# A change to a kernel

A Trainium2 kernel in raw Bass. Each change is traced through the code before it is run; then its result is given, and at the end why.

## The inputs

From the reference program:

~~~python
kernel_name = 'mk_adaln_d1_jaxref_r8_cfa9b4'
~~~

The reference program's inputs, by name, type and shape:

~~~text
L0_attn_x: float32 [16, 256, 128]
L0_attn_w_qkv: float32 [128, 3072]
L0_attn_w_o: float32 [1024, 128]
L0_attn_log_p: float32 [16, 1, 1]
L0_attn_log_a: float32 [16, 1, 1]
L0_attn_w1: float32 [32, 32]
L0_attn_b1: float32 [32]
L0_attn_w2: float32 [32, 16]
L0_attn_b2: float32 [16]
L0_ffn_gate_w: float32 [8, 128]
L0_ffn_lb_bias: float32 [8]
L0_ffn_expert_gate_w: float32 [8, 64, 128]
L0_ffn_expert_up_w: float32 [8, 64, 128]
L0_ffn_expert_down_w: float32 [8, 128, 64]
L0_ffn_shared_gate_w: float32 [128, 128]
L0_ffn_shared_up_w: float32 [128, 128]
L0_ffn_shared_down_w: float32 [128, 128]
L0_c: float32 [16, 128]
L0_wmod: float32 [128, 768]
~~~

## The kernel

This version passes the check below. Parts that the changes do not touch are left out, as marked.

~~~python
import numpy as np
import concourse.bass as bass
from concourse import mybir
from contextlib import ExitStack
B, L, HID, H, D = 16, 256, 128, 16, 64
TT = L // 128
NT = B * TT
NPAIR = H // 2
E, I, TOPK = 8, 64, 2
HC = 2 * H
RI = 4
RP = 2 * RI
NP = L // RP
NB = 8
PPB = NP // NB
W = [32 * (k + 1) for k in range(NB)]
LEAD = RP * (PPB - 1)
SLACK = RP
SLOT = [w + SLACK for w in W]
CHUNKS = []
for k in range(NB):
    n = max(1, min(PPB, L // W[k]))
    for a in range(0, PPB, n):
        CHUNKS.append((k, a, n, W[k] if n > 1 else RP * (PPB * k + a + 1)))
NCH = len(CHUNKS)
NGRP = NP // 4 + NP // 8
SCALE = D ** -0.5
WS = 64.0
EPS_LN, EPS_TOP, FAR = 1e-5, 1e-8, -1e30
MODC, P_FREE = 13, 17
ROUTER_STEPS = 25
def row_pair_keys(p):
    return RP * (p + 1)
def shape_constants():
# ... lines 35 to 40 left out
    rope = np.concatenate([np.tile(cos, (2, 1)), np.tile(sin, (2, 1))], 1) / f(WS)
# ... lines 42 to 50 left out
    return {
# ... lines 52 to 54 left out
        "k_rank": np.tile(E - np.arange(E, dtype=f), (128, NT)).astype(f),
    }
def build(nc, a, out):
    f32, bf16, f16 = mybir.dt.float32, mybir.dt.bfloat16, mybir.dt.float16
    ALU, ACT, AX = mybir.AluOpType, mybir.ActivationFunctionType, mybir.AxisListType
    ds = bass.ds
    ctx = ExitStack()
    def sb(name, shape, dt=f32):
        return ctx.enter_context(nc.sbuf_tensor(name, shape, dt))
    def sem(name):
        return ctx.enter_context(nc.semaphore(name))
    def wait(eng, s, v):
        if not (isinstance(v, int) and v <= 0):
            eng.wait_ge(s, v)
    with ctx:
# ... lines 70 to 82 left out
        gcur, gb = sb("gcur", [128, 2 * HID]), sb("gb", [128, B, HID])
        xall = sb("xall", [128, NT + TT, HID])
        hT = sb("hT", [128, 2, B * L], f16)
        tmax, half = sb("tmax", [128, NT]), sb("half", [128, NT])
        xn, h32 = sb("xn", [128, TT, HID]), sb("h32", [128, L])
        hcur = sb("hcur", [128, 2, L], f16)
        x1 = sb("x1", [128, TT, HID])
        qT, kz = sb("qT", [128, 2, L]), sb("kz", [128, 2, 2, L])
        tmp = sb("tmp", [128, 4, 2 * L])
        V = sb("V", [128, TT, H * D])
        S0, S1 = sb("S0", [128, 2, H, 128], f16), sb("S1", [128, 2, H, L], f16)
        X = [sb(f"X{k}", [128, 2 * PPB * SLOT[k]], f16) for k in range(NB)]
        Hs = sb("Hs", [128, 2, 512])
# ... lines 96 to 98 left out
        OT = sb("OT", [128, 4, L])
        bna, bnc = sb("bna", [128, TT, 6]), sb("bnc", [128, TT, 6])
        st1, st2 = sb("st1", [128, 2, TT]), sb("st2", [128, 2, TT])
        rlog = sb("rlog", [128, NT * E])
        gw = sb("gw", [128, 2, E], f16)
        top1, top2 = sb("top1", [128, NT]), sb("top2", [128, NT])
        tot, wm = sb("tot", [128, 4 * E]), sb("wm", [128, 4])
        def flat(t):
            return t[:, :, :].rearrange("p a b -> p (a b)")
        PT1f, P0f, P1f, PT0f = flat(PT1), flat(P0), flat(P1), flat(PT0)
        wraw, gwraw = PT0f[:, 0:3 * H * D], P0f[:, 0:E]
        kdist, w1k, w1raw, selraw = P1f[:, 0:L + SLACK], P1f[:, 512:640], P1f[:, 640:768], P1f[:, 768:832]
        rraw = P1f[:, 2048:4096]
        NG = (E + 2) * I
        S1f = S1[:, :, :, :].rearrange("p s h l -> p (s h l)").bitcast(f32)
        wmod = S1f[:, 0:6 * HID]
        eraw = S1f[:, 2048:2048 + 2 * NG]
        ew = wrot[:, :, 0:2 * NG]
        wf = wqkv[:, :, :].rearrange("p s n -> p (s n)").bitcast(f32)
        dn = wf[:, 0:5 * HID].rearrange("p (m n) -> p m n", n=HID)
        lbb, ones, rank, pickraw = wf[:, 768:1024], wf[:, 1024:1152], wf[:, 1152:1408], wf[0:E, 1408:1920]
        rt = PT1f.rearrange("p (k n) -> p k n", n=NT * E)
        Vb = V[:, 1, :].bitcast(bf16)
        maskb, mcur, mT = Vb[:, 0:NT * E], Vb[:, 256:256 + 4 * E], Vb[0:E, 512:1024]
        pickb, identb = Vb[0:E, 1024:1536], Vb[:, 1536:1664]
        acts = P1f[:, 0:5 * 512].rearrange("p (m n) -> p m n", n=512)
        sil = P0f[:, 0:1024].rearrange("p (m n) -> p m n", n=512)
        res = P0f[:, 1024:2048].rearrange("p (m n) -> p m n", n=512)
        bank = [ctx.enter_context(nc.psum_tensor(f"bank{n}", [128, 512], f32)) for n in range(8)]
        four = [bank[n] for n in (0, 1, 4, 5)]
        other = [bank[n] for n in (2, 3, 6, 7)]
        s_in = [sem(f"s_in{n}") for n in range(6)]
        s_zero = sem("s_zero")
        s_w12 = sem("s_w12")
        s_act0, s_dve0, s_pe0 = sem("s_act0"), sem("s_dve0"), sem("s_pe0")
        s_hi, s_wl = sem("s_hi"), sem("s_wl")
        s_cb, s_gt, s_gd = sem("s_cb"), sem("s_gt"), sem("s_gd")
        s_bn, s_st, s_pw, s_xn = sem("s_bn"), sem("s_st"), sem("s_pw"), sem("s_xn")
        s_tr, s_md, s_hh, s_ht = sem("s_tr"), sem("s_md"), sem("s_hh"), sem("s_ht")
        s_hc = sem("s_hc")
        s_qk, s_rm, s_ra = sem("s_qk"), sem("s_rm"), sem("s_ra")
        s_sc, s_sh, s_l0, s_l1 = sem("s_sc"), sem("s_sh"), sem("s_l0"), sem("s_l1")
        s_x = [sem(f"s_rows{k}") for k in range(NB)]
        s_vp, s_v = sem("s_vp"), sem("s_v")
        s_h, s_g, s_l, s_m = sem("s_h"), sem("s_g"), sem("s_l"), sem("s_m")
        s_nm, s_e, s_rc, s_n = sem("s_nm"), sem("s_e"), sem("s_rc"), sem("s_n")
        s_t, s_td, s_ta = sem("s_t"), sem("s_td"), sem("s_ta")
        s_pv, s_o, s_yp, s_y, s_x1 = sem("s_pv"), sem("s_o"), sem("s_yp"), sem("s_y"), sem("s_x1")
        s_xs, s_b2, s_st2, s_pw2, s_xn2 = sem("s_xs"), sem("s_b2"), sem("s_st2"), sem("s_pw2"), sem("s_xn2")
        s_tr2, s_md2, s_hh2, s_hl2, s_rp, s_rl = (sem(n) for n in ("s_tr2", "s_md2", "s_hh2", "s_hl2", "s_rp", "s_rl"))
        s_ones = sem("s_ones")
        s_gs = sem("s_gs")
        s_seen = sem("s_seen")
        s_inm, s_ine = sem("s_inm"), sem("s_ine")
        s_eh, s_el = sem("s_eh"), sem("s_el")
        s_dr, s_al, s_tp, s_wm = sem("s_dr"), sem("s_al"), sem("s_tp"), sem("s_wm")
        s_mc, s_mtp, s_mt, s_mb = sem("s_mc"), sem("s_mtp"), sem("s_mt"), sem("s_mb")
        s_gp, s_up, s_si, s_a1, s_a2 = sem("s_gp"), sem("s_up"), sem("s_si"), sem("s_a1"), sem("s_a2")
        s_dp, s_r1, s_r2, s_out = sem("s_dp"), sem("s_r1"), sem("s_r2"), sem("s_out")
        def p_slot(p):
            return P0[:, p, :] if p < NP // 2 else P1[:, p - NP // 2, :]
        def pt_view(g):
            dst, q = (PT0, g) if g < NP // 4 else (PT1, g - NP // 4)
            return dst[:, :, 32 * q:32 * q + 32].rearrange("p h i -> p i h")
        def rows(t, n):
            return t.rearrange("p (a n) -> p a n", n=n)
        block = ctx.enter_context(nc.Block())
        FIRST = [min(c for c in range(NCH) if CHUNKS[c][0] == k) for k in range(NB)]
        NPROJ, NSC = 2 * NPAIR, 2 * NPAIR
        HG = NGRP // 2
        NORM_AT, MOD_AT, ROUTE_AT = 6, 9, 15
        FIRST_AT = 13
        @block.sync
        def _(sp):
            def x_rows(lo, hi):
                return a["x"][128 * lo:128 * hi, :].rearrange("(t p) n -> p t n", p=128)
            sp.dma_start(xall[:, 0:TT, :], x_rows(0, TT)).then_inc(s_in[5], 16)
            for dst, src in ((cT[:, 0, :], "cT"), (pac[:, 0:2], "pa"), (kdist, "k_dist"), (wmod, "wmod"),
                             (ident[:, :], "k_ident"), (selraw, "k_sel")):
                sp.dma_start(dst, a[src]).then_inc(s_in[0], 16)
            for dst, src in ((wraw, "wqkv"), (rraw, "wrot"), (rope[:, :], "k_rope")):
                sp.dma_start(dst, a[src]).then_inc(s_in[2], 16)
            sp.wait_ge(s_zero, 3)
            for i in range(RI):
                c = slice(HC * i, HC * (i + 1))
                for j in range(2):
                    sp.dma_start(w1raw[HC * i + H * j:HC * i + H * (j + 1), c], a["w1"][0:H, :]).then_inc(s_w12, 16)
                    sp.dma_start(w1k[64 * j + H * i:64 * j + H * (i + 1), c], a["w1"][H:HC, :]).then_inc(s_w12, 16)
                sp.dma_start(w2d[c, H * i:H * (i + 1)], a["w2"]).then_inc(s_w12, 16)
            for dst, src in ((logadd[:, :], "k_future"), (b1c[:, :], "b1"), (b2c[:, :], "b2")):
                sp.dma_start(dst, a[src]).then_inc(s_in[3], 16)
            sp.dma_start(wo[:, :, :], a["wo"].rearrange("(c p) n -> p c n", p=128)).then_inc(s_in[3], 16)
            sp.dma_start(gwraw, a["gwT"]).then_inc(s_in[4], 16)
            sp.dma_start(xall[:, TT:NT, :], x_rows(TT, NT)).then_inc(s_in[1], 16)
            def move_scores(b):
                sp.wait_ge(s_zero, 6 + NB)
                for k in range(NB):
                    src, it = (S0, 0) if k < NB // 2 else (S1, 1)
                    if k == 0:
                        wait(sp, s_l0, NPAIR * (b + 1))
                    if k == NB // 2:
                        wait(sp, s_l1, NPAIR * (b + 1))
                    for par in range(2):
                        for m in range(PPB):
                            row = 32 * (k % (NB // 2)) + RP * m + RI * par
                            at = (par * PPB + m) * SLOT[k] + LEAD - RP * m
                            sp.dma_start(X[k][:, at:at + W[k]], src[row:row + RI, :, :, 0:W[k]]).then_inc(s_x[k], 16)
            move_scores(0)
            with sp.Fori(1, B) as b:
                move_scores(b)
            sp.wait_ge(s_vp, 4 * B)
            for dst, src in ((lbb, "lbb"), (rank, "k_rank"), (pickraw, "k_pick"), (dn[:, 4, :], "sdT")):
                sp.dma_start(dst, a[src]).then_inc(s_inm, 16)
            sp.dma_start(dn[:, 0:4, :], a["edT"].rearrange("(m p) n -> p m n", p=128)).then_inc(s_inm, 16)
            for k in range(NB):
                sp.wait_ge(s_x[k], 16 * 2 * PPB * B)
            at = 0
            for src in ("egT", "sgT", "euT", "suT"):
                n = a[src].shape[1]
                sp.dma_start(eraw[:, at:at + n], a[src]).then_inc(s_ine, 16)
                at += n
            def store(g, u):
                sp.wait_ge(s_r2, g + u + 1)
                sp.dma_start(out[ds((g + u) * 512, 512), :].rearrange("(t p) n -> p t n", p=128),
                             rows(res[:, u, :], HID)).then_inc(s_out, 16)
            with sp.Fori(0, NT // 8) as r2:
                for u in range(2):
                    store(r2 * 2, u)
            sp.wait_ge(s_out, 16 * (NT // 4))
        @block.gpsimd
        def _(pool):
            def first_rstd(b):
                wait(pool, s_st, b + 1)
                pool.tensor_tensor(st1[:, 1, :], st1[:, 1, :], half[:, 0:TT], ALU.pow).then_inc(s_pw, 1)
            pool.memset(w1raw, 0.0).then_inc(s_zero, 1)
            pool.memset(w1k, 0.0).then_inc(s_zero, 1)
            pool.memset(w2d[:, :], 0.0).then_inc(s_zero, 1)
            pool.memset(half[:, :], -0.5).then_inc(s_zero, 1)
            pool.memset(kz[:, :, :, :], 0.0).then_inc(s_zero, 1)
            pool.memset(xall[:, NT:, :], 0.0).then_inc(s_zero, 1)
            for k in range(NB):
                pool.memset(X[k][:, :], 0.0).then_inc(s_zero, 1)
            pool.wait_ge(s_zero, 4)
            first_rstd(0)
            pool.wait_ge(s_dve0, P_FREE)
            pool.wait_ge(s_wl, 3)
            pool.memset(P0[:, :, :], 0.0).then_inc(s_zero, 1)
            pool.memset(P1[:, :, :], 0.0).then_inc(s_zero, 1)
            def rope_adds(b):
                for n in range(NPROJ):
                    c, u = n // 2, n // 2 % 2
                    wait(pool, s_rm, NPROJ * b + n + 1)
                    t = tmp[:, n % 4, :]
                    if n % 2 == 0:
                        if c >= 2 or not isinstance(b, int):
                            wait(pool, s_sc, NSC * b + 2 * max(c - 1, 0))
                        wait(pool, s_ra, 3 * NPAIR * b + 3 * c)
                        pool.tensor_tensor(qT[:, u, :], t[:, 0:L], t[:, L:2 * L], ALU.add).then_inc(s_ra, 1)
                    else:
                        for e in range(2):
                            r = slice(64 * e, 64 * e + 64)
                            wait(pool, s_ra, 3 * NPAIR * b + 3 * c + 1 + e)
                            pool.tensor_tensor(kz[r, u, e, :], t[r, 0:L], t[r, L:2 * L], ALU.add).then_inc(s_ra, 1)
            def second_norm(b):
                wait(pool, s_x1, b + 1)
                pool.tensor_copy(xall[:, ds(b * TT, TT), :], x1[:, :, :]).then_inc(s_xs, 1)
                wait(pool, s_st2, b + 1)
                pool.tensor_tensor(st2[:, 1, :], st2[:, 1, :], half[:, 0:TT], ALU.pow).then_inc(s_pw2, 1)
            rope_adds(0)
            first_rstd(1)
            with pool.Fori(1, B) as b:
                rope_adds(b)
                second_norm(b - 1)
                first_rstd(b + 1)
            second_norm(B - 1)
            pool.wait_ge(s_vp, 4 * B)
            pool.memset(ones, 1.0).then_inc(s_ones, 1)
        @block.scalar
        def _(act):
            act.wait_ge(s_in[0], 96)
            act.activation(cT[:, 1, :], cT[:, 0, :], ACT.Exp, scale=-1.0).then_inc(s_act0, 1)
            act.wait_ge(s_dve0, 1)
            act.activation(pac[:, 4:6], pac[:, 2:4], ACT.Exp, scale=-1.0).then_inc(s_act0, 1)
            act.wait_ge(s_act0, 2)
            act.activation(pac[:, 6:8], pac[:, 4:6], ACT.Ln, bias=1.0).then_inc(s_act0, 1)
            act.wait_ge(s_dve0, 5)
            act.activation(kdist, kdist, ACT.Ln, scale=pac[:, 9:10], bias=1.0).then_inc(s_act0, 1)
            act.wait_ge(s_in[2], 48)
            act.activation(wqkv[:, 0, :], wraw, ACT.Copy, scale=WS).then_inc(s_hi, 1)
            act.activation(wrot[:, 0, :], rraw, ACT.Copy, scale=WS).then_inc(s_hi, 1)
            act.wait_ge(s_in[4], 16)
            act.activation(gw[:, 0, :], gwraw, ACT.Copy, scale=WS).then_inc(s_hi, 1)
            def first_modulate(b):
                wait(act, s_tr, b + 1)
                if not isinstance(b, int) or b >= 2:
                    wait(act, s_ht, b - 1)
                act.activation(h32[:, :], bank[3][:, 0:L], ACT.Identity,
                               scale=modc[:, 1, ds(b, 1)], bias=modc[:, 0, ds(b, 1)]).then_inc(s_md, 1)
            act.wait_ge(s_dve0, MODC)
            first_modulate(0)
            def score_highs(b, c):
                wait(act, s_sc, NSC * b + 2 * c + 1)
                if c == 0:
                    for k in range(NB):
                        wait(act, s_x[k], 16 * 2 * PPB * b)
                act.activation(S0[:, 0, 2 * c:2 * c + 2, :], rows(bank[(2, 6)[c % 2]][:, 0:256], 128), ACT.Copy, scale=SCALE).then_inc(s_sh, 1)
                wait(act, s_sc, NSC * b + 2 * c + 2)
                act.activation(S1[:, 0, 2 * c:2 * c + 2, :], rows(bank[(3, 7)[c % 2]][:, :], L), ACT.Copy, scale=SCALE).then_inc(s_sh, 1)
            def exps(b, c):
                if c == 0:
                    wait(act, s_nm, b + 1)
                for p in range(4 * c, 4 * c + 4):
                    w = row_pair_keys(p)
                    act.activation(p_slot(p)[:, 0:w], p_slot(p)[:, 0:w], ACT.Exp, bias=mx[:, p:p + 1],
                                   accum_out=rs[:, p:p + 1]).then_inc(s_e, 1)
            def finish_attention(b):
                for g in range(1, NGRP, 2):
                    wait(act, s_t, NGRP * b + g + 1)
                    act.activation(pt_view(g), rows(four[g % 4][:, :], H), ACT.Copy).then_inc(s_ta, 1)
                for c in range(NPAIR):
                    if c >= 4:
                        wait(act, s_yp, NPAIR * b + c - 3)
                    wait(act, s_pv, NPAIR * b + c + 1)
                    act.activation(OT[:, c % 4, :], other[c % 4][:, 0:L], ACT.Copy).then_inc(s_o, 1)
            def second_modulate(b):
                wait(act, s_tr2, b + 1)
                act.activation(h32[:, :], bank[0][:, 0:L], ACT.Identity,
                               scale=modc[:, 3, ds(b, 1)], bias=modc[:, 2, ds(b, 1)]).then_inc(s_md2, 1)
            def mlp_side(b, norm):
                for n in range(4):
                    wait(act, s_vp, 4 * b + n + 1)
                    act.activation(V[:, n // 2, 512 * (n % 2):512 * (n % 2) + 512], bank[2 + n % 2][:, :], ACT.Copy, scale=1 / WS).then_inc(s_v, 1)
                for c, (k, m, n, w) in enumerate(CHUNKS):
                    N = 2 * n * w
                    if c >= 2:
                        wait(act, s_l, NCH * b + c - 1)
                    wait(act, s_h, NCH * b + c + 1)
                    act.activation(Hs[:, c % 2, 0:N], bank[4 + c % 2][:, 0:N], ACT.Gelu, bias=b1c[:, :], scale=1 / WS).then_inc(s_g, 1)
                    if norm and c == MOD_AT:
                        second_modulate(b - 1)
                    if c == FIRST_AT + 2:
                        first_modulate(b + 1)
            for c in range(NPAIR):
                score_highs(0, c)
            act.wait_ge(s_in[3], 64)
            mlp_side(0, False)
            with act.Fori(1, B) as b:
                exps(b - 1, 0)
                exps(b - 1, 1)
                for c in range(NPAIR):
                    score_highs(b, c)
                    if c + 2 < NPAIR:
                        exps(b - 1, c + 2)
                finish_attention(b - 1)
                mlp_side(b, True)
            for c in range(NPAIR):
                exps(B - 1, c)
            finish_attention(B - 1)
            second_modulate(B - 1)
            act.wait_ge(s_ine, 64)
            act.activation(ew[:, 0, :], eraw, ACT.Copy, scale=WS).then_inc(s_eh, 1)
            act.wait_ge(s_dr, 1)
            act.activation(rt[:, 1, :], rlog[:, :], ACT.Exp, scale=-1.0).then_inc(s_al, 1)
            def silus(g):
                for m in range(5):
                    if m >= 2 or not isinstance(g, int):
                        wait(act, s_a1, g * 5 + m - 1)
                    wait(act, s_gp, g * 5 + m + 1)
                    act.activation(sil[:, m % 2, :], bank[m % 2][:, :], ACT.Silu, scale=1 / WS).then_inc(s_si, 1)
            silus(0)
            with act.Fori(1, NT // 4) as g:
                silus(g)
        @block.vector
        def _(dve):
            count = [0]
            def step(ins):
                count[0] += 1
                ins.then_inc(s_dve0, 1)
                dve.wait_ge(s_dve0, count[0])
            dve.wait_ge(s_in[0], 96)
            step(dve.scalar_tensor_tensor(pac[:, 2:4], pac[:, 0:2], -1.0, pac[:, 0:2], ALU.mult, ALU.max))
            dve.wait_ge(s_act0, 1)
            step(dve.tensor_scalar(cT[:, 2, :], cT[:, 1, :], 1.0, None, ALU.add))
            step(dve.reciprocal(cT[:, 1, :], cT[:, 2, :]))
            step(dve.tensor_tensor(cT[:, 3, :], cT[:, 0, :], cT[:, 1, :], ALU.mult))
            dve.wait_ge(s_act0, 3)
            step(dve.scalar_tensor_tensor(pac[:, 8:10], pac[:, 0:2], 0.0, pac[:, 6:8], ALU.max, ALU.add))
            step(dve.tensor_scalar(pac[:, 10:11], pac[:, 8:9], -1.0, None, ALU.mult))
            step(dve.tensor_copy(identh[:, :], ident[:, :]))
            step(dve.tensor_copy(sel[:, :], selraw))
            def variances(st, mean_, var, s, at, n0):
                me, ve, mo, vo = (st[:, :, j] for j in (1, 2, 4, 5))
                k = [0]
                def part(ins):
                    k[0] += 1
                    ins.then_inc(s, 1)
                    wait(dve, s, at + n0 + k[0])
                part(dve.tensor_tensor(mean_, me, mo, ALU.add))
                part(dve.tensor_scalar(mean_, mean_, 0.5, None, ALU.mult))
                part(dve.tensor_tensor(me, me, mo, ALU.subtract))
                part(dve.scalar_tensor_tensor(me, me, 0.25, me, ALU.mult, ALU.mult))
                part(dve.tensor_tensor(ve, ve, vo, ALU.add))
                part(dve.scalar_tensor_tensor(ve, ve, 1.0 / HID, me, ALU.mult, ALU.add))
                return dve.tensor_scalar(var, ve, EPS_LN, None, ALU.add)
            def spread(b):
                dve.tensor_copy(cbc[:, :], cT[:, 3, ds(b, 1)].to_broadcast([128, 128])).then_inc(s_cb, 1)
            def gate(b):
                wait(dve, s_gt, b + 1)
                g = bank[2][:, 0:2 * HID]
                dve.tensor_scalar(h32[:, :], g, 0.0, 2.0, ALU.is_ge, ALU.mult).then_inc(s_gs, 1)
                dve.tensor_scalar(gcur[:, :], g, -1.0, 0.25, ALU.mult, ALU.max).then_inc(s_gs, 1)
                wait(dve, s_gs, 3 * b + 2)
                dve.tensor_tensor(gcur[:, :], gcur[:, :], g, ALU.max).then_inc(s_gs, 1)
                wait(dve, s_gs, 3 * b + 3)
                dve.scalar_tensor_tensor(gb[:, ds(b, 1), :].rearrange("p a n -> p (a n)"), h32[:, HID:], -1.0, gcur[:, HID:], ALU.add, ALU.mult)
                dve.scalar_tensor_tensor(gcur[:, 0:HID], h32[:, 0:HID], -1.0, gcur[:, 0:HID], ALU.add, ALU.mult).then_inc(s_gd, 1)
            def first_stats(b):
                for t in range(TT):
                    dve.bn_stats(bna[:, t, :], xall[:, ds(b * TT + t, 1), :].rearrange("p a n -> p (a n)")).then_inc(s_bn, 1)
                wait(dve, s_bn, 8 * b + 2)
                variances(bna, st1[:, 0, :], st1[:, 1, :], s_bn, 8 * b, 2).then_inc(s_st, 1)
            def first_rows(b):
                wait(dve, s_pw, b + 1)
                if not isinstance(b, int) or b >= 2:
                    wait(dve, s_tr2, b - 1)
                for t in range(TT):
                    ins = dve.tensor_scalar(xn[:, t, :], xall[:, ds(b * TT + t, 1), :].rearrange("p a n -> p (a n)"),
                                            st1[:, 0, t:t + 1], st1[:, 1, t:t + 1], ALU.subtract, ALU.mult)
                ins.then_inc(s_xn, 1)
            def first_parts(b):
                wait(dve, s_md, b + 1)
                dve.tensor_copy(hcur[:, 0, :], h32[:, :]).then_inc(s_hh, 1)
                wait(dve, s_hh, b + 1)
                dve.tensor_tensor(hcur[:, 1, :], h32[:, :], hcur[:, 0, :], ALU.subtract).then_inc(s_hc, 1)
# ... lines 433 to 454 left out
            dve.wait_ge(s_hi, 1)
            dve.scalar_tensor_tensor(wqkv[:, 1, :], wraw, WS, wqkv[:, 0, :], ALU.mult, ALU.subtract).then_inc(s_wl, 1)
            dve.wait_ge(s_hi, 2)
            dve.scalar_tensor_tensor(wrot[:, 1, :], rraw, WS, wrot[:, 0, :], ALU.mult, ALU.subtract).then_inc(s_wl, 1)
            dve.wait_ge(s_hi, 3)
            dve.scalar_tensor_tensor(gw[:, 1, :], gwraw, WS, gw[:, 0, :], ALU.mult, ALU.subtract).then_inc(s_wl, 1)
            first_parts(0)
            def proj_and_scores(b, soft):
                def products(c):
                    for n in (2 * c, 2 * c + 1):
                        if n >= 4 or not isinstance(b, int):
                            wait(dve, s_ra, 3 * NPAIR * b + 3 * (c - 2) + (1 if n % 2 == 0 else 3))
                        wait(dve, s_qk, NPROJ * b + n + 1)
                        dve.tensor_tensor(tmp[:, n % 4, :], four[n % 4][:, :], rope[:, :], ALU.mult).then_inc(s_rm, 1)
# ... lines 469 to 472 left out
                for c in range(NPAIR):
# ... lines 474 to 476 left out
                    dve.scalar_tensor_tensor(S0[:, 1, 2 * c:2 * c + 2, :], rows(bank[(2, 6)[c % 2]][:, 0:256], 128), SCALE,
                                             S0[:, 0, 2 * c:2 * c + 2, :], ALU.mult, ALU.subtract).then_inc(s_l0, 1)
                    wait(dve, s_sh, NSC * b + 2 * c + 2)
                    dve.scalar_tensor_tensor(S1[:, 1, 2 * c:2 * c + 2, :], rows(bank[(3, 7)[c % 2]][:, :], L), SCALE,
# ... lines 481 to 483 left out
            def normalise(b, c):
                wait(dve, s_e, NP * b + 4 * c + 4)
                dve.reciprocal(rr[:, 4 * c:4 * c + 4], rs[:, 4 * c:4 * c + 4]).then_inc(s_rc, 1)
                wait(dve, s_rc, NPAIR * b + c + 1)
                for p in range(4 * c, 4 * c + 4):
                    w = row_pair_keys(p)
                    ins = dve.tensor_scalar(p_slot(p)[:, 0:w], p_slot(p)[:, 0:w], rr[:, p:p + 1], None, ALU.mult)
                ins.then_inc(s_n, 1)
            def finish_attention(b):
                for g in range(0, NGRP, 2):
                    wait(dve, s_t, NGRP * b + g + 1)
                    dve.tensor_copy(pt_view(g), rows(four[g % 4][:, :], H)).then_inc(s_td, 1)
                wait(dve, s_yp, NPAIR * (b + 1))
                for t in range(TT):
                    ins = dve.tensor_tensor(xn[:, t, :], bank[t][:, 0:HID], gcur[:, 0:HID], ALU.mult)
                ins.then_inc(s_y, 1)
                wait(dve, s_y, b + 1)
                dve.tensor_tensor(x1[:, :, :], xall[:, ds(b * TT, TT), :], xn[:, :, :], ALU.add).then_inc(s_x1, 1)
                wait(dve, s_x1, b + 1)
                for t in range(TT):
# ... lines 504 to 506 left out
            def second_rows(b):
                wait(dve, s_pw2, b + 1)
                for t in range(TT):
                    ins = dve.tensor_scalar(xn[:, t, :], x1[:, t, :], st2[:, 0, t:t + 1], st2[:, 1, t:t + 1], ALU.subtract, ALU.mult)
                ins.then_inc(s_xn2, 1)
            def second_parts(b):
                wait(dve, s_md2, b + 1)
                dve.tensor_copy(hcur[:, 0, :], h32[:, :]).then_inc(s_hh2, 1)
                wait(dve, s_hh2, b + 1)
                dve.tensor_tensor(hcur[:, 1, :], h32[:, :], hcur[:, 0, :], ALU.subtract).then_inc(s_hl2, 1)
                wait(dve, s_hl2, b + 1)
                dve.tensor_copy(hT[:, :, ds(b * L, L)], hcur[:, :, :]).then_inc(s_ht, 1)
            def second_logits(b):
                wait(dve, s_rp, b + 1)
                dve.tensor_scalar(rlog[:, ds(b * TT * E, TT * E)], bank[1][:, 0:TT * E], 1 / WS, None, ALU.mult).then_inc(s_rl, 1)
            def maxima(b, norm):
                for c, (k, m, n, w) in enumerate(CHUNKS):
# ... lines 524 to 568 left out
            def rstep(ins):
                n_[0] += 1
                ins.then_inc(s_dr, 1)
                dve.wait_ge(s_dr, n_[0])
            def by_e(x):
                return x.rearrange("p (t e) -> p t e", e=E)
# ... lines 575 to 579 left out
            def top(of, dst, m):
                rstep(dve.tensor_reduce(m, by_e(of), AX.X, ALU.max))
                rstep(dve.tensor_tensor(by_e(eq), by_e(of), m.unsqueeze(2).to_broadcast([128, NT, E]), ALU.is_equal))
                rstep(dve.tensor_tensor(eq, eq, rank, ALU.mult))
                rstep(dve.tensor_reduce(tmax[:, :], by_e(eq), AX.X, ALU.max))
                rstep(dve.tensor_tensor(by_e(dst), by_e(eq), tmax[:, :].unsqueeze(2).to_broadcast([128, NT, E]), ALU.is_equal))
            m1, m2 = top1[:, :], top2[:, :]
            top(sc_, fi, m1)
            rstep(dve.scalar_tensor_tensor(s2_, fi, -4.0, sc_, ALU.mult, ALU.add))
            top(s2_, mk, m2)
            rstep(dve.tensor_tensor(mk, mk, fi, ALU.add))
            rstep(dve.tensor_copy(maskb, mk))
            rstep(dve.tensor_tensor(m1, m1, m2, ALU.add))
            rstep(dve.tensor_scalar(m1, m1, EPS_TOP, None, ALU.add))
            rstep(dve.reciprocal(m2, m1))
            rstep(dve.tensor_tensor(wt, mk, sc_, ALU.mult))
            rstep(dve.tensor_tensor(by_e(wt), by_e(wt), m2.unsqueeze(2).to_broadcast([128, NT, E]), ALU.mult))
            rstep(dve.tensor_reduce(tot[:, 0:E], wt.rearrange("p (t e) -> p e t", e=E), AX.X, ALU.add))
            rstep(dve.tensor_reduce(tot[:, E:2 * E], mk.rearrange("p (t e) -> p e t", e=E), AX.X, ALU.add))
            rstep(dve.tensor_copy(identb, ident[:, :]))
            rstep(dve.tensor_copy(pickb, pickraw))
            assert n_[0] == ROUTER_STEPS
            dve.wait_ge(s_eh, 1)
            dve.scalar_tensor_tensor(ew[:, 1, :], eraw, WS, ew[:, 0, :], ALU.mult, ALU.subtract).then_inc(s_el, 1)
            dve.wait_ge(s_tp, 1)
            rstep(dve.tensor_scalar(tot[:, 2 * E:3 * E], bank[7][:, E:2 * E], 1.0, None, ALU.max))
            rstep(dve.reciprocal(tot[:, 3 * E:4 * E], tot[:, 2 * E:3 * E]))
            rstep(dve.tensor_tensor(tot[:, 0:E], tot[:, 3 * E:4 * E], bank[7][:, 0:E], ALU.mult))
            tv = tot[:, 0:E].rearrange("p (m a) -> p m a", a=2)
            rstep(dve.tensor_copy(wm[0:64, :], tv[0:64, :, 0]))
            rstep(dve.tensor_copy(wm[64:128, :], tv[64:128, :, 1]))
            for m in range(4):
                last = dve.tensor_scalar(dn[:, m, :], dn[:, m, :], wm[:, m:m + 1], None, ALU.mult)
            last.then_inc(s_wm, 1)
            def experts(g, u):
                gg = g + u
                first = isinstance(gg, int) and gg == 0
                wait(dve, s_mtp, gg)
                dve.tensor_copy(mcur, maskb[:, ds(gg * 4 * E, 4 * E)]).then_inc(s_mc, 1)
                wait(dve, s_mb, gg * 4)
                wait(dve, s_mtp, gg + 1)
                dve.tensor_copy(mT, bank[5][:, :].bitcast(bf16)[0:E, 0:512]).then_inc(s_mt, 1)
                wait(dve, s_dp, gg)
                for m in range(5):
                    wait(dve, s_si, gg * 5 + m + 1)
                    wait(dve, s_up, gg * 5 + m + 1)
                    dve.scalar_tensor_tensor(acts[:, m, :], bank[2 + m % 2][:, :], 1 / WS, sil[:, m % 2, :], ALU.mult, ALU.mult).then_inc(s_a1, 1)
                    if m < 4:
                        wait(dve, s_a1, gg * 5 + m + 1)
                        wait(dve, s_mb, gg * 4 + m + 1)
                        dve.tensor_tensor(acts[:, m, :], acts[:, m, :], bank[4][:, :], ALU.mult).then_inc(s_a2, 1)
                if not isinstance(gg, int):
                    wait(dve, s_out, 16 * g)
                wait(dve, s_dp, gg + 1)
                for t in range(4):
                    last = dve.tensor_tensor(res[:, u, HID * t:HID * (t + 1)], bank[6][:, HID * t:HID * (t + 1)],
                                             gb[:, ds(2 * gg + t // 2, 1), :].rearrange("p a n -> p (a n)"), ALU.mult)
                last.then_inc(s_r1, 1)
                wait(dve, s_r1, gg + 1)
                r = rows(res[:, u, :], HID)
                dve.tensor_tensor(r, r, xall[:, ds(gg * 4, 4), :], ALU.add).then_inc(s_r2, 1)
            experts(0, 0)
            experts(0, 1)
            with dve.Fori(1, NT // 8) as r2:
                for u in range(2):
                    experts(r2 * 2, u)
        @block.tensor
        def _(pe):
            def mm(o, l, r, start=True, stop=True, **kw):
                return pe.matmul(o, l, r, start=start, stop=stop, **kw)
            def mm3(o, l, r):
                mm(o, l(0), r(0), stop=False)
                mm(o, l(0), r(1), start=False, stop=False)
                return mm(o, l(1), r(0), start=False)
            pe.wait_ge(s_in[0], 96)
            pe.wait_ge(s_dve0, 4)
            for j, part in enumerate((0, 1, 3, 4)):
                last = mm(bank[2][:, B * j:B * (j + 1)], wmod[:, HID * part:HID * (part + 1)], cT[:, 3, :])
            last.then_inc(s_pe0, 1)
            pe.wait_ge(s_dve0, MODC)
            for par in range(2):
                r = slice(64 * par, 64 * par + 64)
                last = mm(bank[4 + par][:, 0:L + SLACK], w1k[r, :], kdist[r, :])
            last.then_inc(s_pe0, 1)
            def gates_product(b):
                wait(pe, s_cb, b + 1)
                mm(bank[2][:, 0:2 * HID], cbc[:, :], wg[:, :]).then_inc(s_gt, 1)
            def first_transposes(b):
                wait(pe, s_xn, b + 1)
                for t in range(TT):
                    last = pe.transpose(bank[3][:, 128 * t:128 * (t + 1)], xn[:, t, :], ident[:, :])
                last.then_inc(s_tr, 1)
            first_transposes(0)
            def proj(b, n):
                c, base = n // 2, (0, H * D)[n % 2]
                o = four[n % 4]
                if n == 0:
                    wait(pe, s_hc, b + 1)
                if n >= 4:
                    wait(pe, s_rm, NPROJ * b + n - 3)
                at = base + 128 * c
                mm3(o[:, 0:L], lambda j: wqkv[:, j, at:at + 128], lambda j: hcur[:, j, :])
                mm3(o[:, L:2 * L], lambda j: wrot[:, j, at:at + 128], lambda j: hcur[:, j, :]).then_inc(s_qk, 1)
            def scores(b, c):
                u = c % 2
# ... lines 685 to 689 left out
                if c >= 2:
                    wait(pe, s_l0, NPAIR * b + c - 1)
                mm(rows(bank[(2, 6)[u]][:, 0:256], 128), qT[:, u, 0:128], kz[:, u, :, 0:128]).then_inc(s_sc, 1)
                if c >= 2:
                    wait(pe, s_l1, NPAIR * b + c - 1)
                mm(rows(bank[(3, 7)[u]][:, :], L), qT[:, u, 128:256], kz[:, u, :, :]).then_inc(s_sc, 1)
            def proj_and_scores(b):
                for n in range(4):
                    proj(b, n)
                for c in range(NPAIR):
                    if c + 2 < NPAIR:
                        proj(b, 2 * c + 4)
                        proj(b, 2 * c + 5)
                    scores(b, c)
            def finish_attention(b, done):
                for g in range(NGRP):
# ... lines 706 to 711 left out
                    for j in range(4):
                        last = pe.transpose(four[g % 4][:, 128 * j:128 * (j + 1)], p_slot(4 * q + j)[:, hi:hi + 128], ident[:, :])
                    last.then_inc(s_t, 1)
                wait(pe, s_td, HG * (b + 1))
                wait(pe, s_ta, HG * (b + 1))
# ... lines 717 to 719 left out
                for c in range(NPAIR):
# ... lines 721 to 723 left out
                    for e in range(2):
                        h, r = 2 * c + e, slice(64 * e, 64 * e + 64)
                        mm(o[r, 0:L], V[:, 0, D * h:D * (h + 1)], PT0[:, h, :], stop=False)
                        last = mm(o[r, 128:L], V[:, 1, D * h:D * (h + 1)], PT1[:, h, :], start=False)
                    last.then_inc(s_pv, 1)
                    if c >= 1:
                        output(b, c - 1)
                output(b, NPAIR - 1)
            def output(b, c):
                wait(pe, s_o, NPAIR * b + c + 1)
                for t in range(TT):
                    last = mm(bank[t][:, 0:HID], OT[:, c % 4, 128 * t:128 * (t + 1)], wo[:, c, :],
                              start=(c == 0), stop=(c == NPAIR - 1))
                last.then_inc(s_yp, 1)
            def second_transposes(b):
                wait(pe, s_xn2, b + 1)
                for t in range(TT):
                    last = pe.transpose(bank[0][:, 128 * t:128 * (t + 1)], xn[:, t, :], ident[:, :])
                last.then_inc(s_tr2, 1)
            def route(b):
                wait(pe, s_hl2, b + 1)
                for t in range(TT):
                    last = mm3(bank[1][:, E * t:E * (t + 1)], lambda j: hcur[:, j, 128 * t:128 * (t + 1)],
                               lambda j: gw[:, j, :])
                last.then_inc(s_rp, 1)
            def values_and_mlp(b, norm):
                for n in range(4):
# ... lines 751 to 754 left out
                    mm3(bank[2 + n % 2][:, :], lambda j: hcur[:, j, 128 * t:128 * (t + 1)],
                        lambda j: wqkv[:, j, at:at + 512]).then_inc(s_vp, 1)
                def hidden(c):
                    k, m, n, w = CHUNKS[c]
# ... lines 759 to 768 left out
                    for j in range(2):
                        for i in range(n):
                            o = bank[4 + c % 2][:, 0:2 * n * w].rearrange("p (a m t) -> p a m t", a=2, m=n)[:, :, i, :]
                            last = mm(o, identh[:, :], t[:, j, :, :], start=False, stop=(j == 1 and i == n - 1), skip_group_check=True)
                    last.then_inc(s_h, 1)
                def logits(c):
                    k, m, n, w = CHUNKS[c]
                    if c >= 2:
                        wait(pe, s_m, NCH * b + c - 1)
                    for par in range(2):
                        v = rows(X[k][:, par * PPB * SLOT[k]:(par + 1) * PPB * SLOT[k]], SLOT[k])[:, m:m + n, W[k] - w:W[k]]
                        mm(rows(bank[6 + c % 2][64 * par:64 * par + 64, 0:n * w], w), sel[:, :], v, stop=False)
                    wait(pe, s_g, NCH * b + c + 1)
                    for par in range(2):
                        last = mm(bank[6 + c % 2][64 * par:64 * par + 64, 0:n * w], w2d[:, :],
                                  Hs[:, c % 2, par * n * w:(par + 1) * n * w], start=False)
                    last.then_inc(s_l, 1)
                hidden(0)
                for c in range(NCH):
# ... lines 788 to 790 left out
                    if c == 0:
                        wait(pe, s_v, 4 * (b + 1))
                        gates_product(b)
                    if norm and c == NORM_AT:
                        second_transposes(b - 1)
                    if c == FIRST_AT:
                        first_transposes(b + 1)
                    if norm and c == ROUTE_AT:
                        route(b - 1)
            pe.wait_ge(s_wl, 3)
            pe.wait_ge(s_zero, 6)
            proj_and_scores(0)
            pe.wait_ge(s_l0, NPAIR)
            pe.wait_ge(s_l1, NPAIR)
            values_and_mlp(0, False)
            with pe.Fori(1, B) as b:
                proj_and_scores(b)
                finish_attention(b - 1, b + 1)
                values_and_mlp(b, True)
            finish_attention(B - 1, B)
            second_transposes(B - 1)
            route(B - 1)
            pe.wait_ge(s_ones, 1)
            pe.wait_ge(s_dr, ROUTER_STEPS)
            mm(bank[7][:, 0:2 * E], ones, tot[:, 0:2 * E]).then_inc(s_tp, 1)
            def experts(g):
                wait(pe, s_mc, g + 1)
                for t in range(4):
                    last = pe.transpose(bank[5][:, :].bitcast(bf16)[0:E, 128 * t:128 * (t + 1)], mcur[:, E * t:E * (t + 1)], identb)
                last.then_inc(s_mtp, 1)
                for m in range(5):
                    if m >= 2 or not isinstance(g, int):
                        wait(pe, s_si, g * 5 + m - 1)
                    mm3(bank[m % 2][:, :], lambda j: ew[:, j, 128 * m:128 * (m + 1)], lambda j: hT[:, j, ds(g * 512, 512)]).then_inc(s_gp, 1)
                    if m >= 2 or not isinstance(g, int):
                        wait(pe, s_a1, g * 5 + m - 1)
                    mm3(bank[2 + m % 2][:, :], lambda j: ew[:, j, NG + 128 * m:NG + 128 * (m + 1)], lambda j: hT[:, j, ds(g * 512, 512)]).then_inc(s_up, 1)
                    if m < 4:
                        if m == 0:
                            wait(pe, s_mt, g + 1)
                        wait(pe, s_a2, g * 4 + m)
                        mm(bank[4][:, :], pickb[:, 128 * m:128 * (m + 1)], mT).then_inc(s_mb, 1)
                wait(pe, s_a2, g * 4 + 4)
                wait(pe, s_a1, g * 5 + 5)
                if isinstance(g, int):
                    pe.wait_ge(s_wm, 1)
                wait(pe, s_r1, g)
                for t in range(4):
                    for m in range(5):
                        last = mm(bank[6][:, HID * t:HID * (t + 1)], acts[:, m, 128 * t:128 * (t + 1)], dn[:, m, :],
                                  start=(m == 0), stop=(m == 4))
                last.then_inc(s_dp, 1)
            pe.wait_ge(s_el, 1)
            experts(0)
            with pe.Fori(1, NT // 4) as g:
                experts(g)
def kernel(**inputs):
    import concourse.bacc as bacc
    from concourse.bass_utils import run_bass_kernel_spmd
    v = {k.removeprefix("L0_"): np.asarray(x) for k, x in inputs.items()}
    arrays = {
        "x": v["attn_x"].reshape(B * L, HID), "wqkv": v["attn_w_qkv"], "wo": v["attn_w_o"],
        "w1": v["attn_w1"], "w2": v["attn_w2"],
        "b1": np.tile(v["attn_b1"], RI)[:, None], "b2": np.tile(v["attn_b2"], 2 * RI)[:, None],
        "pa": np.stack([np.tile(v["attn_log_p"].reshape(-1), 8), np.tile(v["attn_log_a"].reshape(-1), 8)], 1),
        "wrot": v["attn_w_qkv"][:, :2 * H * D].reshape(HID, 2 * H, 2, D // 2)[:, :, ::-1].reshape(HID, 2 * H * D),
        "cT": v["c"].T, "wmod": v["wmod"],
        "egT": v["ffn_expert_gate_w"].reshape(E * I, HID).T, "euT": v["ffn_expert_up_w"].reshape(E * I, HID).T,
        "edT": v["ffn_expert_down_w"].transpose(0, 2, 1).reshape(E * I, HID),
        "sgT": v["ffn_shared_gate_w"].T, "suT": v["ffn_shared_up_w"].T, "sdT": v["ffn_shared_down_w"].T,
        "gwT": v["ffn_gate_w"].T, "lbb": np.tile(v["ffn_lb_bias"], (128, NT)),
    }
    arrays.update(shape_constants())
    arrays = {k: np.ascontiguousarray(x) for k, x in arrays.items()}
    nc = bacc.Bacc("TRN2", target_bir_lowering=False, num_devices=1)
    a = {k: nc.dram_tensor(f"in_{k}", x.shape, mybir.dt.from_np(x.dtype), kind="ExternalInput").ap() for k, x in arrays.items()}
    out = nc.dram_tensor("out_0", (B * L, HID), mybir.dt.float32, kind="ExternalOutput").ap()
    build(nc, a, out)
    r = run_bass_kernel_spmd(nc, [{f"in_{k}": x for k, x in arrays.items()}], core_ids=[0])
    return r.results[0]["out_0"].reshape(B, L, HID)
~~~

## The check

Each version is built for the chip and then run in the instruction-level simulator with its race detector on. The run must end, and the outputs must be finite and agree with the reference within bounds. A version can fail by a data race, a semaphore race, a deadlock, NaN or inf, wrong values, a read of memory that it has not written, or a refusal by the build. The simulator fills memory that was never written with NaN and refuses most reads of bytes that still belong to an earlier tile.

## Change 1, to the kernel above

~~~diff
--- before.py
+++ after.py
@@ -119,9 +119,10 @@
         lbb, ones, rank, pickraw = wf[:, 768:1024], wf[:, 1024:1152], wf[:, 1152:1408], wf[0:E, 1408:1920]
         rt = PT1f.rearrange("p (k n) -> p k n", n=NT * E)
         Vb = V[:, 1, :].bitcast(bf16)
-        maskb, mcur, mT = Vb[:, 0:NT * E], Vb[:, 256:256 + 4 * E], Vb[0:E, 512:1024]
+        maskb = Vb[:, 0:NT * E]
+        mT = S0[:, :, :, :].rearrange("p s h l -> p (s h l)").bitcast(bf16)[0:E, :]
         pickb, identb = Vb[0:E, 1024:1536], Vb[:, 1536:1664]
-        acts = P1f[:, 0:5 * 512].rearrange("p (m n) -> p m n", n=512)
+        acts = [f[:, 0:5 * 512].rearrange("p (m n) -> p m n", n=512) for f in (P1f, PT0f)]
         sil = P0f[:, 0:1024].rearrange("p (m n) -> p m n", n=512)
         res = P0f[:, 1024:2048].rearrange("p (m n) -> p m n", n=512)
         bank = [ctx.enter_context(nc.psum_tensor(f"bank{n}", [128, 512], f32)) for n in range(8)]
@@ -152,7 +153,7 @@
         s_inm, s_ine = sem("s_inm"), sem("s_ine")
         s_eh, s_el = sem("s_eh"), sem("s_el")
         s_dr, s_al, s_tp, s_wm = sem("s_dr"), sem("s_al"), sem("s_tp"), sem("s_wm")
-        s_mc, s_mtp, s_mt, s_mb = sem("s_mc"), sem("s_mtp"), sem("s_mt"), sem("s_mb")
+        s_mtp, s_mt, s_mb = sem("s_mtp"), sem("s_mt"), sem("s_mb")
         s_gp, s_up, s_si, s_a1, s_a2 = sem("s_gp"), sem("s_up"), sem("s_si"), sem("s_a1"), sem("s_a2")
         s_dp, s_r1, s_r2, s_out = sem("s_dp"), sem("s_r1"), sem("s_r2"), sem("s_out")
         def p_slot(p):
@@ -611,38 +612,39 @@
             for m in range(4):
                 last = dve.tensor_scalar(dn[:, m, :], dn[:, m, :], wm[:, m:m + 1], None, ALU.mult)
             last.then_inc(s_wm, 1)
+            for g in range(NT // 4):
+                dve.wait_ge(s_mtp, g + 1)
+                dve.tensor_copy(mT[:, 512 * g:512 * (g + 1)], bank[4 + g % 2][:, :].bitcast(bf16)[0:E, 0:512]).then_inc(s_mt, 1)
             def experts(g, u):
-                gg = g + u
-                first = isinstance(gg, int) and gg == 0
-                wait(dve, s_mtp, gg)
-                dve.tensor_copy(mcur, maskb[:, ds(gg * 4 * E, 4 * E)]).then_inc(s_mc, 1)
-                wait(dve, s_mb, gg * 4)
-                wait(dve, s_mtp, gg + 1)
-                dve.tensor_copy(mT, bank[5][:, :].bitcast(bf16)[0:E, 0:512]).then_inc(s_mt, 1)
-                wait(dve, s_dp, gg)
+                first = isinstance(g, int) and g == 0
+                wait(dve, s_dp, g - 1)
                 for m in range(5):
-                    wait(dve, s_si, gg * 5 + m + 1)
-                    wait(dve, s_up, gg * 5 + m + 1)
-                    dve.scalar_tensor_tensor(acts[:, m, :], bank[2 + m % 2][:, :], 1 / WS, sil[:, m % 2, :], ALU.mult, ALU.mult).then_inc(s_a1, 1)
+                    wait(dve, s_si, g * 5 + m + 1)
+                    wait(dve, s_up, g * 5 + m + 1)
+                    dve.scalar_tensor_tensor(acts[u][:, m, :], bank[2 + m % 2][:, :], 1 / WS, sil[:, m % 2, :], ALU.mult, ALU.mult).then_inc(s_a1, 1)
                     if m < 4:
-                        wait(dve, s_a1, gg * 5 + m + 1)
-                        wait(dve, s_mb, gg * 4 + m + 1)
-                        dve.tensor_tensor(acts[:, m, :], acts[:, m, :], bank[4][:, :], ALU.mult).then_inc(s_a2, 1)
-                if not isinstance(gg, int):
-                    wait(dve, s_out, 16 * g)
-                wait(dve, s_dp, gg + 1)
+                        wait(dve, s_a1, g * 5 + m + 1)
+                        wait(dve, s_mb, g * 4 + m + 1)
+                        dve.tensor_tensor(acts[u][:, m, :], acts[u][:, m, :], bank[4 + m % 2][:, :], ALU.mult).then_inc(s_a2, 1)
+                if not first:
+                    result(g - 1, 1 - u)
+            def result(g, u):
+                if not isinstance(g, int) or g >= 2:
+                    wait(dve, s_out, 16 * (g - 1))
+                wait(dve, s_dp, g + 1)
                 for t in range(4):
-                    last = dve.tensor_tensor(res[:, u, HID * t:HID * (t + 1)], bank[6][:, HID * t:HID * (t + 1)],
-                                             gb[:, ds(2 * gg + t // 2, 1), :].rearrange("p a n -> p (a n)"), ALU.mult)
+                    last = dve.tensor_tensor(res[:, u, HID * t:HID * (t + 1)], bank[6 + u][:, HID * t:HID * (t + 1)],
+                                             gb[:, ds(2 * g + t // 2, 1), :].rearrange("p a n -> p (a n)"), ALU.mult)
                 last.then_inc(s_r1, 1)
-                wait(dve, s_r1, gg + 1)
-                r = rows(res[:, u, :], HID)
-                dve.tensor_tensor(r, r, xall[:, ds(gg * 4, 4), :], ALU.add).then_inc(s_r2, 1)
+                wait(dve, s_r1, g + 1)
+                o = rows(res[:, u, :], HID)
+                dve.tensor_tensor(o, o, xall[:, ds(g * 4, 4), :], ALU.add).then_inc(s_r2, 1)
             experts(0, 0)
-            experts(0, 1)
+            experts(1, 1)
             with dve.Fori(1, NT // 8) as r2:
                 for u in range(2):
-                    experts(r2 * 2, u)
+                    experts(r2 * 2 + u, u)
+            result(NT // 4 - 1, 1)
         @block.tensor
         def _(pe):
             def mm(o, l, r, start=True, stop=True, **kw):
@@ -813,37 +815,45 @@
             pe.wait_ge(s_ones, 1)
             pe.wait_ge(s_dr, ROUTER_STEPS)
             mm(bank[7][:, 0:2 * E], ones, tot[:, 0:2 * E]).then_inc(s_tp, 1)
-            def experts(g):
-                wait(pe, s_mc, g + 1)
-                for t in range(4):
-                    last = pe.transpose(bank[5][:, :].bitcast(bf16)[0:E, 128 * t:128 * (t + 1)], mcur[:, E * t:E * (t + 1)], identb)
+            for g in range(NT // 4):
+                wait(pe, s_mt, g - 1)
+                for t in range(4 * g, 4 * g + 4):
+                    last = pe.transpose(bank[4 + g % 2][:, :].bitcast(bf16)[0:E, 128 * (t % 4):128 * (t % 4 + 1)], maskb[:, E * t:E * (t + 1)], identb)
                 last.then_inc(s_mtp, 1)
+            pe.wait_ge(s_el, 1)
+            pe.wait_ge(s_mt, NT // 4)
+            def down(g, u, t):
+                if t == 0:
+                    wait(pe, s_a2, g * 4 + 4)
+                    wait(pe, s_a1, g * 5 + 5)
+                    wait(pe, s_r1, g - 1)
                 for m in range(5):
-                    if m >= 2 or not isinstance(g, int):
+                    last = mm(bank[6 + u][:, HID * t:HID * (t + 1)], acts[u][:, m, 128 * t:128 * (t + 1)], dn[:, m, :],
+                              start=(m == 0), stop=(m == 4))
+                if t == 3:
+                    last.then_inc(s_dp, 1)
+            def experts(g, u):
+                first = isinstance(g, int) and g == 0
+                for m in range(5):
+                    if m >= 2 or not first:
                         wait(pe, s_si, g * 5 + m - 1)
                     mm3(bank[m % 2][:, :], lambda j: ew[:, j, 128 * m:128 * (m + 1)], lambda j: hT[:, j, ds(g * 512, 512)]).then_inc(s_gp, 1)
-                    if m >= 2 or not isinstance(g, int):
+                    if m >= 2 or not first:
                         wait(pe, s_a1, g * 5 + m - 1)
                     mm3(bank[2 + m % 2][:, :], lambda j: ew[:, j, NG + 128 * m:NG + 128 * (m + 1)], lambda j: hT[:, j, ds(g * 512, 512)]).then_inc(s_up, 1)
                     if m < 4:
-                        if m == 0:
-                            wait(pe, s_mt, g + 1)
-                        wait(pe, s_a2, g * 4 + m)
-                        mm(bank[4][:, :], pickb[:, 128 * m:128 * (m + 1)], mT).then_inc(s_mb, 1)
-                wait(pe, s_a2, g * 4 + 4)
-                wait(pe, s_a1, g * 5 + 5)
-                if isinstance(g, int):
-                    pe.wait_ge(s_wm, 1)
-                wait(pe, s_r1, g)
-                for t in range(4):
-                    for m in range(5):
-                        last = mm(bank[6][:, HID * t:HID * (t + 1)], acts[:, m, 128 * t:128 * (t + 1)], dn[:, m, :],
-                                  start=(m == 0), stop=(m == 4))
-                last.then_inc(s_dp, 1)
-            pe.wait_ge(s_el, 1)
-            experts(0)
-            with pe.Fori(1, NT // 4) as g:
-                experts(g)
+                        wait(pe, s_a2, g * 4 + m - 1)
+                        mm(bank[4 + m % 2][:, :], pickb[:, 128 * m:128 * (m + 1)], mT[:, ds(g * 512, 512)]).then_inc(s_mb, 1)
+                    if m < 4 and not first:
+                        down(g - 1, 1 - u, m)
+            experts(0, 0)
+            pe.wait_ge(s_wm, 1)
+            experts(1, 1)
+            with pe.Fori(1, NT // 8) as r2:
+                for u in range(2):
+                    experts(r2 * 2 + u, u)
+            for t in range(4):
+                down(NT // 4 - 1, 1, t)
 def kernel(**inputs):
     import concourse.bacc as bacc
     from concourse.bass_utils import run_bass_kernel_spmd
~~~

### Trace

1. The diff, hunk by hunk.
- Views: `mcur` is dropped and `maskb` kept. `mT` moves from V to S0 viewed as bf16 `[0:E, :]`. `acts` becomes a list over P1f and PT0f, 2560 columns each.
- Semaphores: `s_mc` is dropped.
- Vector: a loop of eight copies fills `mT` from banks 4 and 5. `experts(g, u)` uses `acts[u]` and bank `4 + m % 2`. `result` is split out and runs one group late, reading bank `6 + u`, with a new `s_out` count.
- Tensor: eight groups of transposes come before the experts. `down` is split into four parts that run inside the next group. The `s_a2`, `s_r1` and `s_mt` counts change. A closing `down` follows the loop.
- `silus` on the Scalar queue and `store` on the sync queue are unchanged.

2. Do the new views fit? S0 is `[128, 2, H, 128]` f16, or 2*16*128 = 4096 two-byte elements, and `mT` needs 8*512 = 4096. `wraw = PT0f[:, 0:3 * H * D]` already takes 3072 columns of PT0f, so 2560 fit. `rraw` reaches column 4096 of P1f. No new tensor is allocated. Both views fit.

3. Is S0 still being read by the score DMAs when `mT` is written? Vector passes `dve.wait_ge(s_eh, 1)` before the copies. Scalar gives `s_eh` after `act.wait_ge(s_ine, 64)`, and sync issues those loads only after `sp.wait_ge(s_x[k], 16 * 2 * PPB * B)` for every k. All the moves out of S0 have landed by then, which closes it.

4. Is `maskb` complete when the transposes read it directly? Tensor waits `s_dr` for ROUTER_STEPS = 25. The assert stands after the copies to `maskb`, `identb` and `pickb`, so all three are written. These views share V but do not overlap: 0:256, 1024:1536 and 1536:1664.

5. Transpose banks. Group g writes bank `4 + g % 2` after `wait(pe, s_mt, g - 1)`. At g = 2 it needs copy 0, count 1, and it waits for 1. At g = 7 it needs copy 5, count 6, and it waits for 6. For the earlier contents, Tensor passed the `s_td` and `s_ta` waits of the last `finish_attention`, which cover the readers of banks 4 and 5. Then `pe.wait_ge(s_mt, NT // 4)` covers all copies before the first `s_mb` product. Ordered.

6. Mask product banks. The product at (g, m) writes bank `4 + m % 2` after `s_a2 >= 4g + m - 1`. At g = 1, m = 0 the last reader of bank 4 is g = 0, m = 2, whose increment makes 3, and the wait is for 3. At m = 1 the last reader is g = 0, m = 3, count 4, and the wait is for 4. At g = 7, m = 0 it is 27 against 27. Four products per group keep the bank parity across groups.

7. The gate and up banks use `m % 2` with five products per group, so parity does not carry over: m = 4 and the next m = 0 both use bank 0 (gate) and bank 2 (up). What orders them? The removed Tensor block had `wait(pe, s_a1, g * 5 + 5)` before its down products, at the end of the same group. That held the next group until all five Vector reads, and through them all five silus, were over. In the new code this wait sits in `down`, which for group g - 1 first runs after the m = 0 products of group g.

8. By hand from g = 0 to g = 1.
- In `experts(0, 0)` at m = 4, Tensor waits `s_si >= 3` and writes bank 0, making `s_gp` 5. It waits `s_a1 >= 3` and writes bank 2, making `s_up` 5. There is no `down` at g = 0.
- `pe.wait_ge(s_wm, 1)` is given before Vector's first expert work and says nothing of m = 4.
- In `experts(1, 1)` at m = 0, `wait(pe, s_si, g * 5 + m - 1)` is `s_si >= 4`. Four silus cover m = 0 to 3. The next `mm3(bank[m % 2][:, :], ...)` writes bank 0.
- The silu of m = 4 reads bank 0 after `s_gp >= 5` and makes `s_si` 5. Nothing makes Tensor wait for 5 here.

Scalar's read of bank 0 and Tensor's write of it are therefore unordered. The PSUM page of the Trainium skill says two engines on one bank and quadrant at once raise a collision and that the hardware does not arbitrate.

9. Could an indirect chain order it? `s_a1 >= 5` would, since Vector multiplies m = 4 only after `s_si >= 5`. Before the m = 0 gate product of group 1, Tensor has waited only for `s_a1 >= 3`. In the silu's direction, its wait is `s_gp >= 5`, which the m = 4 product meets; it does not prevent product 6. The access stays open.

10. The up side has the same shape. Group 1, m = 0 waits `s_a1 >= 4` and writes bank 2, while Vector reads bank 2 for group 0, m = 4, which makes `s_a1` 5. `sil[:, 0, :]` is also exposed: Scalar at g = 1, m = 0 waits `s_a1 >= 4` and `s_gp >= 6`, and neither now implies that Vector has read slot 0 for m = 4. The middle trip g = 4 gives 19 against a needed 20, and g = 7 gives 34 against 35.

11. `acts[u]`: group g waits `s_dp >= g - 1`, which covers down of g - 2, the last reader of that buffer. Banks 6 and 7: `down(g)` waits `s_r1 >= g - 1`, covering result g - 2. Vector's earlier reads of bank 7 for `tot` come before its `s_a2` increments, on which the first down into bank 7 depends. Those are closed.

12. `res` and `s_out`: `result(2, 0)` waits `s_out >= 16` for store 0. Store 1 needs only `s_r2 >= 2`, given by `result(1, 1)` before that wait. Both stores can be in flight on one semaphore. The DMA page of the Trainium skill warns that increments from two such DMAs can fill a count before the first has landed. This is a second possible fault, at g = 2, later than step 8.

13. Is there a circular wait? Vector's `result(0, 0)` waits `s_dp >= 1`, given by `down(0, 0, 3)` within Tensor's group 1 at m = 3. The first part needs `s_a2 >= 4` and `s_a1 >= 5`, from Vector's group 0; part 3, at m = 3, also stands behind `s_si >= 7`, `s_a1 >= 7` and `s_a2 >= 6`, which need Vector's group 1 products m = 0 and 1, and Vector issues those before `result(0, 0)`. `down(2)` needs `s_r1 >= 1`, given at the end of Vector's group 1. The closing `down(7)` and `result(7)` pair up: 8 stores meet `s_out` = 128. No cycle appears.

14. The partly omitted functions do not decide this, because the expert phase is printed in full. Ranking: the missing order on banks 0 and 2 at the turn from group 0 to 1 is met first and recurs at every group. The `sil` slot follows, then the shared `s_out` count at group 2. The forecast is a data race, first between the silu's read of bank 0 and the next group's gate product.

Verdict before the run: it fails with a data race (chance of passing: 4 in 100).

### Result

The version failed with a data race.

~~~text
PsumBankConflict: PSUM bank conflict (core 0): Activation READ(bank0) and the earlier PE WRITE(bank0) both use PSUM bank 0, partitions 0-31, and nothing orders them: the earlier instruction is PE instruction #7614 and engine Activation is only synchronized with PE instructions through #7608.
Prior Instruction I-3890 :  PE Matmult out=[dt.float32@bank0_set:[[512, 128], [1, 512]]] in=[dt.float16@hT_set+512:[[8192, 128], [1, 512]], dt.float16@wrot_set+2048:[[4096, 128], [1, 128]]] start_tensor_calc=False stop_tensor_calc=True tile_size=(128, 128) tile_position=(0, 0)  update:S[s_gp]++1
Current Instruction I-1110 : ACT Activation wait:S[s_gp]>=5 out=[dt.float32@P0_set:[[2048, 128], [1, 512]]] in=[dt.float32@bank0_set:[[512, 128], [1, 512]], 0, 0.015625, 0] func=ActivationFunctionType.Silu  update:S[s_si]++1
~~~

## Trying a fix

Step 8 found it: PE #7614, reading `hT_set+512`, is group 1's gate product in bank 0; the silu waiting `s_gp>=5` knows PE only through #7608. At m = 0 `s_si` must reach `5g`, as must both `s_a1` waits of step 10; step 12's `s_out` wait needs mending too.

~~~diff
--- before.py
+++ after.py
@@ -364,5 +364,5 @@
                 for m in range(5):
                     if m >= 2 or not isinstance(g, int):
-                        wait(act, s_a1, g * 5 + m - 1)
+                        wait(act, s_a1, g * 5 + max(m - 1, 0))
                     wait(act, s_gp, g * 5 + m + 1)
                     act.activation(sil[:, m % 2, :], bank[m % 2][:, :], ACT.Silu, scale=1 / WS).then_inc(s_si, 1)
@@ -630,6 +630,5 @@
                     result(g - 1, 1 - u)
             def result(g, u):
-                if not isinstance(g, int) or g >= 2:
-                    wait(dve, s_out, 16 * (g - 1))
+                wait(dve, s_out, 16 * (g - u))
                 wait(dve, s_dp, g + 1)
                 for t in range(4):
@@ -837,8 +836,8 @@
                 for m in range(5):
                     if m >= 2 or not first:
-                        wait(pe, s_si, g * 5 + m - 1)
+                        wait(pe, s_si, g * 5 + max(m - 1, 0))
                     mm3(bank[m % 2][:, :], lambda j: ew[:, j, 128 * m:128 * (m + 1)], lambda j: hT[:, j, ds(g * 512, 512)]).then_inc(s_gp, 1)
                     if m >= 2 or not first:
-                        wait(pe, s_a1, g * 5 + m - 1)
+                        wait(pe, s_a1, g * 5 + max(m - 1, 0))
                     mm3(bank[2 + m % 2][:, :], lambda j: ew[:, j, NG + 128 * m:NG + 128 * (m + 1)], lambda j: hT[:, j, ds(g * 512, 512)]).then_inc(s_up, 1)
                     if m < 4:
~~~

At m = 0 the three waits now count all five reads of the previous group, so banks 0 and 2 and `sil` slot 0 are free. Vector's group g - 1 needs nothing from group g, so no cycle forms. `16 * (g - u)` makes even groups wait for every issued store; odd groups repeat that count, and the store between comes after the even wait. The left-out lines and register arithmetic remain the risk. Chance of passing: 90 in 100.

The patched version passed the check.

The run confirms that the four edited waits together pass; no edit was tested alone, and the patched version was not run on a chip. The patch cures the bank race and keeps the deferred `down`. Unlike change 1, the next group's first gate product follows the last silu, and its up product follows Vector's read of the last up product, as both did in the kernel at the top. An even group's result also waits for the store just before it.

## Why change 1 failed

The rule comes from the message together with the PSUM page: two engines on one bank and quadrant need an order, and the chip does not arbitrate. Before the change, `wait(pe, s_a1, g * 5 + 5)` closed each Tensor group and gave that order.

A chip can be harmed: overlap raises `PSUM_COLLISION` with wrong reads, and an early product overwrites the sum the silu needs. No chip run is shown.

The trace in hindsight. The real cause was reached. Step 8 decided it with 4 against a needed 5, and step 7 named the moved wait.

The failing run settles the gate pair of steps 8 and 9. The bank 2 and `sil` exposures of step 10 follow from the same counts but were not run to a message.

The second fault, step 12, is also not run alone. `result(2, 0)` waits for 16 while stores 0 and 1 can both be in flight, and store 1's increments are ordered neither after that wait nor after store 0's. The kernel at the top waits for 32 there through `wait(dve, s_out, 16 * g)`, the full count of both. The patched version's `16 * (g - u)` restores that count; group 3 waits for 32 again, which is safe because store 2 is issued after the first wait for 32.

Step 5 leans on the partly omitted `finish_attention`, but its `s_td` and `s_ta` waits are printed.

To carry over. When a block that ends a group moves into the next group, list the waits it carried and recount the first reuse of each bank and buffer slot across the boundary. With an odd number of uses per group, `m % 2` repeats a bank there.
